# A change to a kernel

A Trainium2 kernel in Tile. Each change is traced through the code before it is run; then its result is given, and at the end why.

## The inputs

From the reference program:

~~~python
kernel_name = 'mk_decoder_preln_d1_seqx_r4_f9f6ab'
~~~

The reference program's inputs, by name, type and shape:

~~~text
x: float32 [8, 256, 256]
ctx_1024: float32 [8, 256, 256]
L0_attn_Wq: float32 [256, 256]
L0_attn_bq: float32 [256]
L0_attn_Wk: float32 [256, 256]
L0_attn_bk: float32 [256]
L0_attn_Wv: float32 [256, 256]
L0_attn_bv: float32 [256]
L0_attn_Wo: float32 [256, 256]
L0_attn_bo: float32 [256]
L0_xattn_Wq: float32 [256, 256]
L0_xattn_Wk: float32 [256, 256]
L0_xattn_Wv: float32 [256, 256]
L0_xattn_Wfc: float32 [256, 256]
L0_ffn_gamma: float32 [256]
L0_ffn_beta: float32 [256]
L0_ffn_Wg: float32 [8, 256]
L0_ffn_W1: float32 [8, 256, 1024]
L0_ffn_b1: float32 [8, 1024]
L0_ffn_W2: float32 [8, 1024, 256]
L0_ffn_b2: float32 [8, 256]
~~~

## The kernel

This version passes the check below. Parts that the changes do not touch are left out, as marked.

~~~python
from contextlib import ExitStack
import concourse.bass as bass
import concourse.tile as tile
from concourse import mybir
from concourse.masks import make_identity, make_upper_triangular
from concourse._compat import with_exitstack
F32 = mybir.dt.float32
I32 = mybir.dt.int32
U32 = mybir.dt.uint32
BF16 = mybir.dt.bfloat16
AF = mybir.ActivationFunctionType
ALU = mybir.AluOpType
AX = mybir.AxisListType
ET = mybir.EngineType
P = 128
HEAD_DIM = 16
LN_EPS = 1e-5
NORM_EPS = 1e-6
L2_EPS = 1e-12
GATE_EPS = 1e-9
CLAMPED = "the list is made on the chip and clamped to this range"
ORDERED = mybir.DependencyInfo(mybir.DependencyClass.NoSync, mybir.DependencyReason.SCHED_ONLY)
WRITTEN = mybir.DependencyInfo(mybir.DependencyClass.Sync, mybir.DependencyReason.DATA)
# ... lines 24 to 49 left out
):
    nc = tc.nc
    ctx.enter_context(tc.manual_schedule(engines={ET.PE, ET.SP, ET.DVE, ET.Activation}))
    B, S, D = x.shape
    E, _, F = w1.shape
    KD = D // P
    FC = F // P
    T = S // P
    NT = B * T
    H = P // HEAD_DIM
    VW = P + H
    NTOK = B * S
    CAP = NTOK
    NTILE = E * (CAP // P) + 1
    NSTEP = (2 * NTOK + E * (P - 1)) // P
    RA = B // 2
    NA = -(-(2 * RA * S - E * (P - 1)) // P)
    cpool = ctx.enter_context(tc.tile_pool(name="consts", bufs=1))
    dram = ctx.enter_context(tc.tile_pool(name="dram", bufs=1, space=bass.MemoryType.DRAM))
    w2pool = ctx.enter_context(tc.tile_pool(name="second", bufs=1))
    psum = ctx.enter_context(tc.tile_pool(name="psum", bufs=4, space=bass.MemoryType.PSUM))
    small = ctx.enter_context(tc.tile_pool(name="small", bufs=3))
    slots = dram.tile([NTILE, 2 * P], I32, name="slots")
    slot_rows = slots[:, :].rearrange("q (r c) -> (q r) c", c=2)
    rows_d = dram.tile([NTOK, D], F32, name="rows_d")
    out_rows = out.rearrange("b s d -> (b s) d")
    def ps(name):
        return psum.tile([P, 512], F32, tag="ps", name=name)
    def wide(name):
        return psum.tile([P, 512], F32, tag="wide", name=name)
    def const(name, shape, dtype=F32):
        return cpool.tile(shape, dtype, tag=name, name=name)
    def tokens(t, b):
        return t[S * b : S * (b + 1), :].rearrange("(s p) d -> p s d", p=P)
    x_rows = x.rearrange("b s d -> (b s) d")
    c_rows = cx.rearrange("b s d -> (b s) d")
    ident = const("ident", [P, P])
    make_identity(nc, ident)
    fpool = ctx.enter_context(tc.tile_pool(name="front", bufs=2))
    mpool = ctx.enter_context(tc.tile_pool(name="moe", bufs=2))
    def ft(tag, b, shape=None, bufs=2):
        return fpool.tile(shape or [P, T, D], F32, tag=tag, name=f"{tag}{b}", bufs=bufs)
    xs, cs = {}, {}
    def load(b):
        xs[b] = ft("x", b, bufs=4)
        cs[b] = ft("c", b, bufs=4)
        nc.sync.dma_start(xs[b], tokens(x_rows, b))
        (nc.sync if b else nc.scalar).dma_start(cs[b], tokens(c_rows, b))
    def weight_tile(name, n):
        return const(name, [P, KD, n])
    def fill(t, at, w, queue):
        queue.dma_start(t[:, :, at : at + w.shape[1]], w.rearrange("(k p) n -> p k n", p=P))
    load(0)
    zeros = const("zeros", [P, P])
    nc.vector.memset(zeros, 0.0)
    idle = ps("idle")
    for _ in range(8):
        nc.tensor.matmul(idle[:, 0:P], zeros, zeros, start=True, stop=True)
    mhalf = const("mhalf", [P, 2 * T])
    nc.gpsimd.memset(mhalf, -0.5)
    v_s = const("v", [P, T, KD, VW])
    nc.scalar.activation(
        v_s[:, :, :, P:VW], mhalf[:, 0:1, None, None].to_broadcast([P, T, KD, H]), AF.Exp,
        scale=0.0,
    )
    bq_c = const("bq_c", [P, KD])
    nc.gpsimd.dma_start(bq_c, bq.rearrange("(k p) -> p k", p=P))
    xwkv_s = weight_tile("xwkv_s", 2 * D)
    wq_s = weight_tile("wq_s", D)
    wkv_s = weight_tile("wkv_s", 2 * D)
    wo_s = weight_tile("wo_s", D)
    fill(xwkv_s, 0, xwk, nc.sync)
    fill(xwkv_s, D, xwv, nc.scalar)
    fill(wq_s, 0, wqT, nc.sync)
    fill(wkv_s, 0, wkT, nc.scalar)
    fill(wkv_s, D, wvT, nc.sync)
    bk_b = const("bk_b", [P, D])
    nc.gpsimd.dma_start(bk_b, bk.partition_broadcast(P))
    bv_b = const("bv_b", [P, D])
    nc.gpsimd.dma_start(bv_b, bv.partition_broadcast(P))
    load(1)
    n_b1 = E * FC
    n_rows = n_b1 + 2 * KD
    vrows = const("vrows", [n_rows, P])
    for i, v in enumerate((gamma, beta)):
        at = n_b1 + i * KD
        nc.gpsimd.dma_start(vrows[at : at + KD, :], v.rearrange("(k p) -> k p", p=P))
    nc.gpsimd.dma_start(vrows[0:n_b1, :], b1.rearrange("e (c p) -> (e c) p", p=P))
    bo_b = const("bo_b", [P, D])
    nc.gpsimd.dma_start(bo_b, bo.partition_broadcast(P))
    fill(wo_s, 0, woT, nc.sync)
    xwq_s = weight_tile("xwq_s", D)
    fill(xwq_s, 0, xwq, nc.sync)
    load(2)
    xwfc_s = weight_tile("xwfc_s", D)
    fill(xwfc_s, 0, xwfc, nc.sync)
    wg_s = weight_tile("wg_s", E)
    fill(wg_s, 0, wgT, nc.sync)
    headsx = const("headsx", [P, VW])
    triu = const("triu", [P, P])
# ... lines 150 to 157 left out
    before = const("before", [P, NT + 1, E], BF16)
    eye8 = const("eye8", [P, E])
    slot0 = const("slot0", [P, E])
    steps_f = const("steps_f", [1, NSTEP])
    upto = const("upto", [1, E, E])
    def iota_f(t, shape, pattern, base=0):
        ti = const(t.name + "_i", shape, I32)
        nc.gpsimd.iota(ti, pattern=pattern, base=base, channel_multiplier=0)
        nc.vector.tensor_copy(t, ti)
    def masks():
        blocks = [[-HEAD_DIM, H], [0, HEAD_DIM]]
        nc.gpsimd.memset(headsx[:, 0:P], 0.0)
        nc.gpsimd.affine_select(
            out=headsx[:, 0:P], in_=headsx[:, 0:P], compare_op=ALU.is_gt, fill=1.0,
            base=1 - HEAD_DIM, pattern=blocks, channel_multiplier=1,
        )
        nc.gpsimd.affine_select(
            out=headsx[:, 0:P], in_=headsx[:, 0:P], compare_op=ALU.is_ge, fill=0.0,
            base=0, pattern=blocks, channel_multiplier=1,
        )
        nc.vector.tensor_copy(
            headsx[:, P:VW], headsx[:, 0:P].rearrange("p (h c) -> p h c", c=HEAD_DIM)[:, :, 0]
        )
    def tables():
        make_upper_triangular(nc, triu, val=1.0, diag=False)
        nc.vector.tensor_copy(triu_h, triu)
        nc.gpsimd.memset(ones_h, 1.0)
        nc.gpsimd.memset(before[:, 0, :], 0.0)
        iota_f(eye8, [P, E], [[1, E]])
        nc.vector.tensor_scalar_mul(slot0, eye8, float(CAP))
        iota_f(steps_f, [1, NSTEP], [[1, NSTEP]])
        nc.vector.tensor_tensor(
            upto,
            eye8[0:1, :, None].to_broadcast([1, E, E]),
            eye8[0:1, None, :].to_broadcast([1, E, E]),
            ALU.is_ge,
        )
        nc.gpsimd.iota(
            pay[:, :, :, 0], pattern=[[P, NT], [0, 2]], base=0, channel_multiplier=1
        )
        nc.vector.tensor_copy(tok, pay[:, 0:T, 0, 0])
        iota_f(back, [P, P], [[-1, P]], P - 1)
        for t in range(T):
            nc.vector.tensor_tensor(
                tok_e[:, t],
                eye8[:, :, None].to_broadcast([P, E, E]),
                eye8[:, None, :].to_broadcast([P, E, E]),
                ALU.is_equal,
            )
            nc.vector.tensor_scalar_mul(tok_e[:, t], tok_e[:, t], tok[:, t : t + 1])
    def empty_slots():
        nc.gpsimd.memset(pads, 0)
        nc.gpsimd.memset(spare, 0)
        nc.gpsimd.iota(pads[:, :, 0], pattern=[[1, P]], base=0, channel_multiplier=0)
        nc.sync.dma_start(slots[0 : NTILE - 1, :], pads[:, :, :].rearrange("p r c -> p (r c)"))
        nc.sync.dma_start(
            slots[NTILE - 1 : NTILE, :], pads[0:1, :, :].rearrange("p r c -> p (r c)")
        )
# ... lines 216 to 220 left out
    def vector_columns():
        p = ps("pv")
        nc.tensor.transpose(p[:, 0:n_rows], vrows, ident[0:n_rows, 0:n_rows])
        nc.vector.tensor_copy(vcols, p[:, 0:n_rows])
    def query_bias():
        nc.vector.tensor_scalar_add(bq1, bq_c, 1.0)
        nc.vector.tensor_scalar_mul(bqn, bq_c, -1.0)
    gwg = const("gwg", [P, KD, E])
    glog = const("glog", [P, E])
    beta_w = const("beta_w", [P, KD, P])
    def gate_weights():
        for k in range(KD):
            nc.vector.tensor_scalar_mul(gwg[:, k, :], wg_s[:, k, :], gamma_c[:, k : k + 1])
            nc.vector.tensor_copy(
                beta_w[:, k, :], beta_c[:, k : k + 1].to_broadcast([P, P])
            )
    def gate_row():
        p = ps("pglog")
        for k in range(KD):
            nc.tensor.matmul(
                p[:, 0:E], beta_w[:, k, :], wg_s[:, k, :], start=(k == 0), stop=(k == KD - 1)
            )
        nc.vector.tensor_copy(glog, p[:, 0:E])
    behind = []
    def in_turn(ins):
        for name in behind:
            tc.add_manual_dep(ins.ins, name, ORDERED, reason="in the order of the source")
        behind[:] = [ins.ins.name]
    def stats(src, name):
        st = small.tile([P, T, 6], F32, tag="st", name=f"st_{name}")
        mv = small.tile([P, T, 2], F32, tag="mv", name=f"mv_{name}")
        for t in range(T):
            nc.vector.bn_stats(st[:, t, :], src[:, t, :])
            nc.vector.bn_aggr(mv[:, t, :], st[:, t, :])
        return mv
    def inverse_root(dst, src):
        n = src.shape[1]
        in_turn(nc.gpsimd.tensor_tensor(dst, src, mhalf[:, 0:n], ALU.pow))
    def norm_apply(dst, src, mv, rs):
        for t in range(T):
            nc.vector.tensor_scalar(
                dst[:, t, :], src[:, t, :], mv[:, t, 0:1], rs[:, t : t + 1],
                op0=ALU.subtract, op1=ALU.mult,
            )
    def norm_root(src, name):
        mv = stats(src, name)
        ve = small.tile([P, T], F32, tag="ve", name=f"ve_{name}")
        nc.vector.tensor_scalar_add(ve, mv[:, :, 1], LN_EPS)
        rs = small.tile([P, T], F32, tag="rs", name=f"rs_{name}")
        inverse_root(rs, ve)
        return mv, rs
    def inverse_length(ss, name):
        n = small.tile([P, T], F32, tag="l2n", name=f"l2n_{name}")
        in_turn(nc.gpsimd.tensor_scalar_max(n, ss, L2_EPS * L2_EPS))
        r = small.tile([P, T], F32, tag="l2r", name=f"l2r_{name}")
        inverse_root(r, n)
        return r
    def turned(src, name):
        p = ps(name)
        for k in range(KD):
            for t in range(T):
                at = k * S + t * P
                nc.tensor.transpose(p[:, at : at + P], src[:, t, k * P : (k + 1) * P], ident)
        return p.rearrange("p (k s) -> p k s", k=KD)
    def project(p, srcT, w, width, t):
        for k in range(KD):
            nc.tensor.matmul(
                p[:, 0:width], srcT[:, k, t * P : (t + 1) * P], w[:, k, 0:width],
                start=(k == 0), stop=(k == KD - 1),
            )
    def halves(p):
        return p.rearrange("p (t d) -> p t d", t=T)
    def first_stats(st):
        b = st["b"]
        st["n1"] = norm_root(xs[b], f"a{b}")
    def first_norm(st):
        b = st["b"]
        mv, rs = st["n1"]
        off = small.tile([P, T], F32, tag="off", name=f"off{b}")
        nc.vector.scalar_tensor_tensor(off, mv[:, :, 0], -1.0, rs, op0=ALU.mult, op1=ALU.mult)
        st["h"] = ft("h1", b, bufs=1)
        for t in range(T):
            nc.scalar.activation(
                st["h"][:, t, :], xs[b][:, t, :], AF.Identity,
                bias=off[:, t : t + 1], scale=rs[:, t : t + 1],
            )
    def residual(st):
        b = st["b"]
        in_turn(nc.gpsimd.tensor_tensor(
            xs[b], xs[b], bo_b[:, None, :].to_broadcast([P, T, D]), ALU.add
        ))
    def turn_context(st):
        b = st["b"]
        st["cT"] = ft("cT", b, [P, KD, S], bufs=1)
        nc.scalar.copy(st["cT"], turned(cs[b], f"ptc{b}"))
    def turn_normed(st):
        b = st["b"]
        st["hT"] = ft("hT", b, [P, KD, S], bufs=1)
        nc.scalar.copy(st["hT"], turned(st["h"], f"pth{b}"))
    def context(st, t):
# ... lines 321 to 323 left out
        if t == 0:
            st["ssk"] = small.tile([P, T], F32, tag="ssk", name=f"ssk{b}")
            st["vx"] = ft("tmp", f"vx{b}", bufs=2)
            st["prod"] = ft("prod", b, bufs=1)
        junk = fpool.tile([P, D], BF16, tag="junk", name=f"junkk{b}{t}", bufs=1)
# ... lines 329 to 333 left out
        if t + 1 == T:
            st["rn"] = inverse_length(st["ssk"], f"k{b}")
    def queries(st):
        b = st["b"]
        p = st["pq"] = ps(f"pq{b}").rearrange("p (m s) -> p m s", m=KD)
# ... lines 339 to 349 left out
        nc.scalar.activation(ex, ex, AF.Exp, scale=-1.0)
    def lift_queries(st):
        st["qT"] = ft("qT", st["b"], [P, KD, S])
        for m in range(KD):
            nc.vector.scalar_tensor_tensor(
                st["qT"][:, m, :], st["pq"][:, m, :], bq1[:, m : m + 1], st["exq"][:, m, :],
                op0=ALU.add, op1=ALU.max,
            )
    def keys(st, t):
        b = st["b"]
        p = wide(f"pkv{b}_{t}")
# ... lines 361 to 369 left out
        )
    def key_powers(st):
        ex = st["exk"] = ft("tmp", f"exk{st['b']}", bufs=2)
        nc.scalar.activation(ex, st["k"], AF.Relu, scale=-1.0)
        nc.scalar.activation(ex, ex, AF.Exp, scale=-1.0)
    def lift_keys(st):
        nc.vector.scalar_tensor_tensor(
            st["k"], st["k"], 1.0, st["exk"], op0=ALU.add, op1=ALU.max
        )
    def state(st):
        b = st["b"]
        whole = st["pstate"] = ps(f"pstate{b}")
# ... lines 382 to 392 left out
    def context_sum(st):
        b = st["b"]
        p = st["pstate"][:, KD * VW : KD * VW + KD]
        for m in range(KD):
            for t in range(T):
                nc.tensor.matmul(
                    p[:, m : m + 1], st["prod"][:, t, m * P : (m + 1) * P], st["rn"][:, t : t + 1],
                    start=(t == 0), stop=(t == T - 1),
                )
        st["kv"] = small.tile([P, KD], F32, tag="kvc", name=f"kvc{b}")
        nc.vector.tensor_copy(st["kv"], p)
    def attend(st):
        b = st["b"]
        st["o"] = ft("o", b, bufs=1)
        st["pat"] = []
        for t in range(T):
            p = ps(f"pat{b}_{t}")[:, 0 : KD * VW].rearrange("p (m c) -> p m c", m=KD)
            st["pat"].append(p)
            for m in range(KD):
                nc.tensor.matmul(
                    p[:, m, :], st["qT"][:, m, t * P : (t + 1) * P], st["kvz"][:, m, :],
                    start=True, stop=True,
                )
    def attended(st):
        b = st["b"]
        for t, p in enumerate(st["pat"]):
            den = small.tile([P, KD, H], F32, tag="den", name=f"den{b}_{t}")
            nc.vector.tensor_scalar_add(den, p[:, :, P:VW], NORM_EPS)
            nc.vector.reciprocal(den, den)
            nc.vector.tensor_tensor(
                st["o"][:, t, :].rearrange("p (m h c) -> p m h c", m=KD, h=H),
                p[:, :, 0:P].rearrange("p m (h c) -> p m h c", h=H),
                den[:, :, :, None].to_broadcast([P, KD, H, HEAD_DIM]),
                ALU.mult,
            )
    def turn_attended(st):
        b = st["b"]
        st["oT"] = ft("turned", f"oT{b}", [P, KD, S])
        nc.scalar.copy(st["oT"], turned(st["o"], f"pto{b}"))
    def attention_out(st):
        b = st["b"]
        p = st["po"] = halves(ps(f"po{b}"))
        for t in range(T):
            project(p[:, t, :], st["oT"], wo_s, D, t)
    def second_stats(st):
        b = st["b"]
        st["x1"] = ft("x1", b, bufs=1)
        nc.vector.tensor_tensor(st["x1"], st["po"], xs[b], ALU.add)
        st["n2"] = norm_root(st["x1"], f"b{b}")
    def second_norm(st):
        b = st["b"]
        st["h2"] = ft("h2", b, bufs=1)
        norm_apply(st["h2"], st["x1"], *st["n2"])
    def add_context(st, drain=False):
        b = st["b"]
        st["xc"] = ft("xc", b)
        if drain:
            nc.vector.tensor_tensor(st["xc"], st["x1"], cs[b], ALU.add)
        else:
            in_turn(nc.gpsimd.tensor_tensor(st["xc"], st["x1"], cs[b], ALU.add))
    def turn_second(st):
        b = st["b"]
        st["x2T"] = ft("turned", f"x2T{b}", [P, KD, S])
        nc.scalar.copy(st["x2T"], turned(st["h2"], f"pt2{b}"))
    def cross_queries(st):
        b = st["b"]
        p = halves(ps(f"pq2{b}"))
        for t in range(T):
            project(p[:, t, :], st["x2T"], xwq_s, D, t)
        st["q2"] = ft("q2", b, bufs=1)
        nc.scalar.copy(st["q2"], p)
        ss = small.tile([P, T], F32, tag="ssq", name=f"ssq{b}")
        junk = fpool.tile([P, D], BF16, tag="junk", name=f"junkq{b}", bufs=1)
        for t in range(T):
            nc.scalar.activation(junk, p[:, t, :], AF.Square, accum_out=ss[:, t : t + 1])
        st["rq"] = inverse_length(ss, f"q{b}")
    def turn_queries(st):
        b = st["b"]
        p = turned(st["q2"], f"ptq{b}")
        st["q2T"] = ft("turned", f"q2T{b}", [P, KD, S])
        for m in range(KD):
            nc.scalar.activation(
                st["q2T"][:, m, :], p[:, m, :], AF.Copy, scale=st["kv"][:, m : m + 1]
            )
    def cross_out(st):
        b = st["b"]
        p = halves(ps(f"pfc{b}"))
        for t in range(T):
            project(p[:, t, :], st["q2T"], xwfc_s, D, t)
        x2 = st["x2"] = ft("x2", b)
        for t in range(T):
            nc.vector.scalar_tensor_tensor(
                x2[:, t, :], p[:, t, :], st["rq"][:, t : t + 1], st["xc"][:, t, :],
                op0=ALU.mult, op1=ALU.add,
            )
        mv = stats(x2, f"c{b}")
        ve = small.tile([P, 2, T], F32, tag="ve2", name=f"ve2_{b}")
        nc.vector.tensor_scalar(
            ve[:, 0, :], mv[:, :, 1], 1.0 + LN_EPS, LN_EPS * LN_EPS, op0=ALU.mult, op1=ALU.add
        )
        nc.vector.tensor_scalar_add(ve[:, 1, :], mv[:, :, 1], LN_EPS)
        rs = small.tile([P, 2, T], F32, tag="rs2", name=f"rs2_{b}")
        inverse_root(rs.rearrange("p a t -> p (a t)"), ve.rearrange("p a t -> p (a t)"))
        st["n4"] = mv, rs
    def last_norms(st):
        b = st["b"]
        mv, rs = st["n4"]
        st["h4"] = ft("h4", b, bufs=1)
        norm_apply(st["h4"], st["x2"], mv, rs[:, 0, :])
        nc.sync.dma_start(tokens(rows_d, b), st["h4"])
        sb = st["sb"] = small.tile([P, 2, T], F32, tag="sb", name=f"sb{b}")
        nc.vector.tensor_scalar_add(sb[:, 0, :], rs[:, 1, :], 1.0)
        nc.vector.scalar_tensor_tensor(
            sb[:, 1, :], mv[:, :, 0], -1.0, rs[:, 1, :], op0=ALU.mult, op1=ALU.mult
        )
    def base(st):
        b = st["b"]
        x3 = st["x2"]
        for t in range(T):
            nc.scalar.activation(
                x3[:, t, :], x3[:, t, :], AF.Identity,
                bias=st["sb"][:, 1, t : t + 1], scale=st["sb"][:, 0, t : t + 1],
            )
        bases.append(nc.sync.dma_start(tokens(out_rows, b), x3).ins.name)
    def turn_last(st):
        b = st["b"]
        st["h4T"] = ft("turned", f"h4T{b}", [P, KD, S])
        nc.scalar.copy(st["h4T"], turned(st["h4"], f"pt4{b}"))
    puts, bases, sums = [], [], []
    def named(st):
        def new(name, shape, dtype=F32):
            t = st[name] = small.tile(shape, dtype, tag=name, name=f"{name}{st['b']}")
            return t
        return new
    def logits(st):
        b = st["b"]
        p = st["plog"] = ps(f"plog{b}")[:, 0 : T * E].rearrange("p (t e) -> p t e", e=E)
        for t in range(T):
            project(p[:, t, :], st["h4T"], gwg, E, t)
    def choose(st):
        new = named(st)
        at = st["b"] * T
        lg = new("lg", [P, T, E])
        nc.vector.tensor_tensor(
# ... lines 537 to 556 left out
        for t in range(T):
            nc.vector.tensor_tensor(
                before[:, at + t + 1, :], before[:, at + t, :], both[:, t, :], ALU.add
            )
    def powers(st, beside_gelu):
        ex = st["ex"]
        if not beside_gelu:
            nc.scalar.activation(ex, ex, AF.Exp)
            return
        th = named(st)("th", [P, T, E])
        nc.scalar.activation(th, ex, AF.Tanh, scale=0.5)
        nc.vector.tensor_scalar(ex, th, -1.0, 1.0, op0=ALU.mult, op1=ALU.add)
        nc.vector.reciprocal(ex, ex)
        nc.vector.scalar_tensor_tensor(ex, th, 1.0, ex, op0=ALU.add, op1=ALU.mult)
    def gates(st):
        new = named(st)
        at = st["b"] * T
        ex = st["ex"]
        sums = new("sums", [P, 2, T])
        nc.vector.tensor_reduce(sums[:, 0, :], ex, axis=AX.X, op=ALU.add)
        nc.vector.tensor_reduce(sums[:, 1, :], ex[:, :, 0:2], axis=AX.X, op=ALU.add)
        nc.vector.scalar_tensor_tensor(
# ... lines 579 to 587 left out
    def rank(st):
        b = st["b"]
        at = b * T
        p = st["prank"] = ps(f"prank{b}")[:, 0 : T * E]
        nc.tensor.matmul(
            p, ones_h, before[:, at : at + T, :].rearrange("p t e -> p (t e)"),
            start=True, stop=False,
        )
        nc.tensor.matmul(
            p, triu_h, st["both"].rearrange("p t e -> p (t e)"), start=False, stop=True
        )
    def without(st):
        free = small.tile([P, T, E], BF16, tag="free", name="free")
# ... lines 601 to 609 left out
        st["at"] = mpool.tile([P, T, E, P], BF16, tag="w1", name="at", bufs=3)
        st["free"] = free
    def spread(st, t):
        nc.vector.tensor_tensor(
            st["at"][:, t],
            back[:, None, :].to_broadcast([P, E, P]),
            st["free"][:, t, :, None].to_broadcast([P, E, P]),
            ALU.is_equal,
        )
    def fill_spare(st):
        p = ps("pspare")
        for t in range(T):
            for e in range(E):
                nc.tensor.matmul(
                    p[0:E, 0:P], tok_e[:, t, e, :], st["at"][:, t, e, :],
                    start=(t == 0 and e == 0), stop=(t == T - 1 and e == E - 1),
                )
        nc.vector.tensor_copy(spare[:, :, 0], p[0:E, 0:P])
        nc.sync.dma_start(
            slots[0 : NTILE - 1, :].rearrange("(e q) c -> e q c", e=E)[:, 0, :],
            spare.rearrange("e r c -> e (r c)"),
        )
    def place(st):
        new = named(st)
        at = st["b"] * T
        hot = st["hot"]
        slot = new("slot", [P, T, E])
# ... lines 637 to 642 left out
        nc.vector.tensor_tensor(
            hot, hot, slot[:, :, None, :].to_broadcast([P, T, 2, E]), ALU.mult
        )
        pos = new("pos", [P, T, 2])
# ... lines 647 to 649 left out
    def put(st, *ts):
        at, posi = st["b"] * T, st["posi"]
        earlier = list(behind)
        behind.clear()
        for t in ts or range(T):
            for c in range(2):
                ins = nc.gpsimd.indirect_dma_start(
                    out=slot_rows,
                    out_offset=bass.IndirectOffsetOnAxis(ap=posi[:, t, c : c + 1], axis=0),
                    in_=pay[:, at + t, c, :], in_offset=None,
                ).ins
                tc.declare_no_dep(
                    ins, group="slots", reason="every token and choice has a slot of its own"
                )
                tc.add_to_no_dep_group("slots", ins)
                for name in earlier:
                    tc.add_manual_dep(ins, name, ORDERED, reason="in the order of the source")
                puts.append(ins.name)
                behind.append(ins.name)
    w2_s = w2pool.tile([P, E, FC, D], F32, tag="w2", name="w2_s")
    w2_flat = w2_s.rearrange("p e c d -> p (e c d)")
    w1_rows = w1.rearrange("e d f -> (e d) f")
    b2_flat = b2.rearrange("e d -> (e d)")
    def load_second(e):
        nc.sync.dma_start(w2_s[:, e], w2[e].rearrange("(c p) d -> p c d", p=P))
    def plan_steps(name, after_row, n, tiles_of):
        def new(what, shape, dtype=F32):
            return const(f"{what}_{name}", shape, dtype)
        pc = ps(f"pcount_{name}")
        nc.tensor.matmul(
            pc[:, 0:E], ones_h, before[:, (after_row + 1) * T, :], start=True, stop=True
        )
        tiles, first = tiles_of(pc[0:1, 0:E], new)
        ends = new("ends", [1, E])
        running(ends, tiles, new("cum", [1, E, E]))
        past = new("past", [1, n, E])
        nc.vector.tensor_tensor(
            past,
            steps_f[:, 0:n, None].to_broadcast([1, n, E]),
            ends[:, None, :].to_broadcast([1, n, E]),
            ALU.is_ge,
        )
        lists = new("lists", [1, 2, n])
        nc.vector.tensor_reduce(lists[:, 0, :], past, axis=AX.X, op=ALU.add)
        jump = new("jump", [1, E])
        nc.vector.tensor_scalar(jump, tiles, -1.0, float(CAP // P), op0=ALU.mult, op1=ALU.add)
        if first is not None:
            nc.vector.tensor_tensor(jump, jump, first, ALU.subtract)
            nc.vector.tensor_tensor(
                jump[:, 0 : E - 1], jump[:, 0 : E - 1], first[:, 1:E], ALU.add
            )
        nc.vector.tensor_tensor(past, past, jump[:, None, :].to_broadcast([1, n, E]), ALU.mult)
        nc.vector.tensor_reduce(lists[:, 1, :], past, axis=AX.X, op=ALU.add)
        if first is None:
            nc.vector.tensor_tensor(lists[:, 1, :], lists[:, 1, :], steps_f[:, 0:n], ALU.add)
        else:
            nc.vector.scalar_tensor_tensor(
                lists[:, 1, :], lists[:, 1, :], first[:, 0:1], steps_f[:, 0:n],
                op0=ALU.add, op1=ALU.add,
            )
        nc.vector.tensor_scalar_min(lists[:, 1, :], lists[:, 1, :], float(NTILE - 1))
        nc.vector.tensor_scalar_min(lists[:, 0, :], lists[:, 0, :], float(E - 1))
        if first is not None:
            nc.vector.tensor_tensor(total, ends[:, E - 1 : E], upto_a, ALU.add)
        plan = new("plan", [1, 2, n], I32)
        nc.vector.tensor_copy(plan, lists)
        return plan
    def running(dst, src, cum):
        nc.vector.tensor_tensor(cum, upto, src[:, None, :].to_broadcast([1, E, E]), ALU.mult)
        nc.vector.tensor_reduce(dst, cum, axis=AX.X, op=ALU.add)
    def in_tiles(count, extra, new, name):
        whole = new(f"{name}_i", [1, E], I32)
        nc.vector.tensor_scalar_add(whole, count, float(extra))
        nc.vector.tensor_single_scalar(whole, whole, 7, op=ALU.logical_shift_right)
        t = new(f"{name}_f", [1, E])
        nc.vector.tensor_copy(t, whole)
        return t
    used = const("used", [1, E])
    total = const("total", [1, 1], I32)
    upto_a = const("upto_a", [1, 1])
    nc.vector.memset(upto_a, float(NA))
    def full_tiles(count, new):
        full = in_tiles(count, 0, new, "full")
        nc_ends = new("fends", [1, E])
        running(nc_ends, full, new("fcum", [1, E, E]))
        nc.vector.tensor_tensor(used, full, nc_ends, ALU.subtract)
        nc.vector.tensor_scalar(used, used, float(NA), 0.0, op0=ALU.add, op1=ALU.max)
        nc.vector.tensor_tensor(used, used, full, ALU.min)
        return used, None
    def other_tiles(count, new):
        tiles = in_tiles(count, P - 1, new, "all")
        nc.vector.tensor_tensor(tiles, tiles, used, ALU.subtract)
        return tiles, used
    def said(s, which, engine):
        top = (E, NTILE)[which] - 1
        plan, at = (plans["a"], s) if s < NA else (plans["b"], s - NA)
        return nc.values_load(
            plan[0:1, which, at : at + 1], engines=[engine], min_val=0, max_val=top,
            skip_runtime_bounds_check_because=CLAMPED,
        )
    done = []
    plans, ids, xgs, w1s, b2s, ready, hidden, summed = ({} for _ in range(8))
    def fetch_slots(s):
        q_sp = said(s, 1, ET.SP)
        ids[s] = mpool.tile([P, 2], I32, tag="ids", name=f"ids{s}", bufs=16)
        got = nc.sync.dma_start(ids[s], slot_rows[bass.ds(q_sp * P, P), :])
        if s in (0, NA):
            for name in puts[0 : RA * T * 2] if s == 0 else puts:
                tc.add_manual_dep(got.ins, name, WRITTEN, reason="all slots are written")
    lent = {}
    def own(kind, s, make):
        if s < SURE:
            return make()
        if kind not in lent:
            lent[kind] = make()
        return lent[kind]
    def fetch_weights(s):
        e_sp = said(s, 0, ET.SP)
        w1s[s] = own(
            "w1", s, lambda: mpool.tile([P, KD, F], F32, tag="w1", name=f"w1_{s}", bufs=3)
        )
        nc.sync.dma_start(
            w1s[s], w1_rows[bass.ds(e_sp * D, D), :].rearrange("(k p) f -> p k f", p=P)
        )
        b2s[s] = own(
            "b2", s, lambda: mpool.tile([P, D], F32, tag="b2", name=f"b2_{s}", bufs=3)
        )
        nc.sync.dma_start(b2s[s], b2_flat[bass.ds(e_sp * D, D)].partition_broadcast(P))
    def reach(s):
        return RA * S if s < NA else NTOK
    def gather(s):
        xgs[s] = mpool.tile([P, D], F32, tag="xg", name=f"xg{s}", bufs=6)
        in_turn(nc.gpsimd.indirect_dma_start(
            out=xgs[s][:, :], out_offset=None, in_=rows_d[0 : reach(s), :],
            in_offset=bass.IndirectOffsetOnAxis(ap=ids[s][:, 0:1], axis=0),
        ))
    def turn(s):
        p = own("pt", s, lambda: ps(f"pt_{s}"))
        xg = xgs.pop(s)
        for k in range(KD):
            nc.tensor.transpose(p[:, k * P : (k + 1) * P], xg[:, k * P : (k + 1) * P], ident)
        ready[s] = own("xgT", s, lambda: mpool.tile([P, KD, P], F32, tag="xgT", name=f"xgT{s}"))
        for k in range(KD):
            nc.vector.tensor_scalar(
                ready[s][:, k, :], p[:, k * P : (k + 1) * P],
                gamma_c[:, k : k + 1], beta_c[:, k : k + 1], op0=ALU.mult, op1=ALU.add,
            )
    CHUNKS = [c for pair in zip(range(FC // 2), range(FC // 2, FC)) for c in pair]
    def hidden_tiles(s):
        if s < SURE:
            hT = mpool.tile([P, FC, P], F32, tag="hT", name=f"hT{s}")
            return [hT[:, c, :] for c in range(FC)]
        pair = [ft("x", f"hT{s}{i}", [P, FC // 2, P], bufs=4) for i in range(2)]
        return [pair[c // (FC // 2)][:, c % (FC // 2), :] for c in range(FC)]
    def first_chunk(s, c):
        if c == CHUNKS[0]:
            hT = own("hT", s, lambda: hidden_tiles(s))
            p = own("ph", s, lambda: [
                wide(f"ph_{s}_{i}").rearrange("p (c n) -> p c n", n=P) for i in range(2)
            ])
            hidden[s] = hT, p, said(s, 0, ET.Activation)
        hT, p, e_act = hidden[s]
        half, at = divmod(c, FC // 2)
        p = p[half][:, at, :]
        for k in range(KD):
            nc.tensor.matmul(
                p, w1s[s][:, k, c * P : (c + 1) * P], ready[s][:, k, :],
                start=(k == 0), stop=(k == KD - 1),
            )
        nc.scalar.activation(
            hT[c], p, AF.Gelu_apprx_tanh,
            bias=vcols[:, bass.ds(e_act * FC + c, 1)],
        )
    def second_chunk(s, c):
        if c == CHUNKS[0]:
            summed[s] = own("py", s, lambda: ps(f"py_{s}")), said(s, 0, ET.PE)
        p, e_pe = summed[s]
        nc.tensor.matmul(
            p[:, 0:D], hidden[s][0][c], w2_flat[:, bass.ds((e_pe * FC + c) * D, D)],
            start=(c == CHUNKS[0]), stop=(c == CHUNKS[-1]),
        )
    def add_out(s):
        p, _ = summed.pop(s)
        del hidden[s]
        y = mpool.tile([P, D], F32, tag="y", name=f"y{s}")
        nc.vector.tensor_tensor(y, p[:, 0:D], b2s.pop(s), ALU.add)
        yg = mpool.tile([P, D], F32, tag="yg", name=f"yg{s}", bufs=3)
        nc.scalar.activation(yg, y, AF.Copy, scale=ids[s][:, 1:2].bitcast(F32))
        add = nc.gpsimd.indirect_dma_start(
            out=out_rows[0 : reach(s), :],
            out_offset=bass.IndirectOffsetOnAxis(ap=ids.pop(s)[:, 0:1], axis=0),
            in_=yg[:, :], in_offset=None, compute_op=ALU.add,
        )
        in_turn(add)
        sums.append(add.ins.name)
    SURE = NSTEP - 3
    SLOTS, ROWS, WEIGHTS = 5, 3, 2
    def steps(first, last):
        got = max(NA, first + ROWS)
        for s in range(first, last + 1):
            if s + WEIGHTS < last and s > first:
                fetch_weights(s + WEIGHTS)
            while 5 <= s and got <= min(s + SLOTS, last - 1):
                fetch_slots(got)
                got += 1
            if s + ROWS < last:
                gather(s + ROWS)
            for j, c in enumerate(CHUNKS):
                if s == SURE - 1 and j == 2:
                    seldom()
                took = 0.0
                if s < last:
                    first_chunk(s, c)
                    took += 0.44
                if s > first:
                    second_chunk(s - 1, c)
                    took += 0.43
                if j == FC - 3 and s + 1 < last:
                    turn(s + 1)
                    took += 0.22
                if j + 1 < FC:
                    yield took
            if s > first:
                add_out(s - 1)
            done.append(s)
            yield took
    def seldom():
        n_steps = nc.values_load(
            total[0:1, 0:1], min_val=0, max_val=NSTEP,
            skip_runtime_bounds_check_because=CLAMPED,
        )
        with tc.If(n_steps > SURE):
            for s in range(SURE, NSTEP):
                fetch_slots(s)
            for s in range(SURE, NSTEP):
                gather(s)
            for s in range(SURE, NSTEP):
                fetch_weights(s)
                turn(s)
                for c in CHUNKS:
                    first_chunk(s, c)
                for c in CHUNKS:
                    second_chunk(s, c)
                add_out(s)
    work = steps(0, SURE)
    def meanwhile(us):
        while us > 0.2:
            took = next(work, None)
            if took is None:
                return
            us -= took
    def step_end():
        at = len(done)
        while len(done) == at:
            next(work)
    rows = [{"b": b} for b in range(B)]
    def run(stage, b, *args):
        if 0 <= b < B:
            stage(rows[b], *args)
    seconds = [[], [0], [1, 2], [3, 4], [5, 6], [7], [], []]
    run(first_stats, 0)
    run(turn_context, 0)
    run(first_norm, 0)
    query_bias()
    run(context, 0, 0)
    run(turn_normed, 0)
    run(context, 0, 1)
    run(first_stats, 1)
    run(queries, 0)
    run(residual, 0)
    run(lift_queries, 0)
    run(first_norm, 1)
    run(keys, 0, 0)
    run(keys, 0, 1)
    run(turn_normed, 1)
    run(key_powers, 0)
    vector_columns()
    run(queries, 1)
    masks()
    tables()
    empty_slots()
    run(lift_keys, 0)
    run(turn_context, 1)
    load(3)
    for i in range(1, B):
        if i > 1:
            run(turn_context, i)
            run(turn_normed, i)
        run(choose, i - 3)
        run(state, i - 1)
        run(turn_second, i - 2)
        run(powers, i - 3, False)
        run(add_context, i - 2)
        if i == 4:
            put(rows[0], 0)
        run(gates, i - 3)
        if i > 1:
            run(first_stats, i + 1)
            run(queries, i)
        run(residual, i)
        run(cross_queries, i - 2)
        run(context_sum, i - 1)
        if i > 1:
            run(lift_queries, i)
        run(rank, i - 3)
        run(attend, i - 1)
        if i == 3:
            without(rows[0])
        run(place, i - 3)
        if i > 3:
            run(put, i - 3)
        if i > 1:
            run(first_norm, i + 1)
        run(attended, i - 1)
        if i - 3 == RA - 1:
            plans["a"] = plan_steps("a", RA - 1, NA, full_tiles)
            for s in range(3):
                fetch_slots(s)
        if i - 3 == RA:
            for s in range(3, NA):
                fetch_slots(s)
        if i == 1:
            run(lift_queries, 1)
            run(first_stats, 2)
            run(first_norm, 2)
        run(turn_queries, i - 2)
        run(keys, i, 0)
        if i == 2:
            gate_row()
        if i == 3:
            spread(rows[0], 0)
        run(cross_out, i - 2)
        if i == B - 1:
            gather(0)
            gather(1)
        run(turn_attended, i - 1)
        run(keys, i, 1)
        run(key_powers, i)
        if i == 3:
            spread(rows[0], 1)
        run(last_norms, i - 2)
        if i == 4:
            put(rows[0], 1)
        run(attention_out, i - 1)
        run(second_stats, i - 1)
        run(lift_keys, i)
        run(base, i - 2)
        run(context, i, 0)
        run(turn_last, i - 2)
        if i == 3:
            fill_spare(rows[0])
        run(second_norm, i - 1)
        run(context, i, 1)
        if i == 1:
            gate_weights()
        run(logits, i - 2)
        if i + 3 < B:
            load(i + 3)
        for e in seconds[i]:
            load_second(e)
        if i - 3 == RA - 1:
            fetch_weights(0)
    gather(2)
    p, q = B - 2, B - 1
    run(choose, p - 1)
    run(state, q)
    run(turn_second, p)
    run(powers, p - 1, True)
    run(gates, p - 1)
    turn(0)
    fetch_weights(1)
    run(rank, p - 1)
    run(cross_queries, p)
    run(context_sum, q)
    meanwhile(0.8)
    run(attend, q)
    run(place, p - 1)
    run(put, p - 1)
    run(attended, q)
    run(add_context, p, True)
    run(turn_queries, p)
    meanwhile(1.7)
    run(cross_out, p)
    run(turn_attended, q)
    meanwhile(0.8)
    run(attention_out, q)
    run(last_norms, p)
    run(second_stats, q)
    fetch_weights(2)
    meanwhile(2.5)
    run(turn_last, p)
    run(base, p)
    meanwhile(0.8)
    run(second_norm, q)
    run(logits, p)
    run(turn_second, q)
    run(choose, p)
    run(powers, p, True)
    meanwhile(1.7)
    run(cross_queries, q)
# ... lines 1050 to 1052 left out
    run(put, p)
    run(add_context, q, True)
    meanwhile(1.7)
    run(turn_queries, q)
# ... lines 1057 to 1064 left out
    run(choose, q)
    run(powers, q, True)
    run(gates, q)
    meanwhile(3.5)
    run(rank, q)
    run(place, q)
    run(put, q)
    step_end()
    plans["b"] = plan_steps("b", B - 1, NSTEP - NA, other_tiles)
    meanwhile(1e6)
    nc_last = nc.gpsimd.memset(mhalf, 0.0)
    tc.add_manual_dep(nc_last.ins, sums[-1], WRITTEN, reason="the last rows are added")
_A, _X, _F = "L0_attn_", "L0_xattn_", "L0_ffn_"
_INS = [
    ("x", False), ("ctx_1024", False),
    (_A + "Wq", True), (_A + "bq", False), (_A + "Wk", True), (_A + "bk", False),
    (_A + "Wv", True), (_A + "bv", False), (_A + "Wo", True), (_A + "bo", False),
    (_X + "Wq", False), (_X + "Wk", False), (_X + "Wv", False), (_X + "Wfc", False),
    (_F + "gamma", False), (_F + "beta", False), (_F + "Wg", True),
    (_F + "W1", False), (_F + "b1", False), (_F + "W2", False), (_F + "b2", False),
]
def kernel(**inputs):
# ... lines 1087 to 1091 left out
    for name, turned in _INS:
        a = _np.asarray(inputs[name])
        a = _np.ascontiguousarray(a.T if turned else a)
        arrays[f"in_{name}_dram"] = a
        args.append(
            nc.dram_tensor(
# ... lines 1098 to 1101 left out
    args.append(nc.dram_tensor("out_0_dram", shape, F32, kind="ExternalOutput").ap())
    with tile.TileContext(nc) as tc:
        decoder_kernel(tc, *args)
    r = _run(nc, [arrays], core_ids=[0])
    return r.results[0]["out_0_dram"]
~~~

## The check

Each version is built for the chip and then run in the instruction-level simulator with its race detector on. The run must end, and the outputs must be finite and agree with the reference within bounds. A version can fail by a data race, a semaphore race, a deadlock, NaN or inf, wrong values, a read of memory that it has not written, or a refusal by the build. The simulator fills memory that was never written with NaN and refuses most reads of bytes that still belong to an earlier tile. Tile gives a tile its slot at its first write; tiles of one tag take their slots in the order in which the code first writes them, while other ready work may be reordered; a deadlock over slots is found when the kernel is built. The race detector takes semaphore waits and drains, with what follows from them, as order. Queue order serves between TensorE's matmuls and transposes, except in the row-tile case below; on another engine it does not order a compute instruction's write after an earlier compute instruction's read, whatever the distance. It also counts as data races, when nothing orders them, two engines on one PSUM bank and 32-partition quadrant, reads included; two matmuls from different row tiles of one tiling mode into one bank and quadrant; and two Pool instructions in which different Q7 cores both read or both write the same 16 partitions, the cores being counted from each operand's start partition. A wait on an engine's compute instruction covers its earlier compute instructions. Most reads of SBUF or PSUM bytes last written under another tensor's name are refused, padding included.

## Change 1, to the kernel above

~~~diff
--- before.py
+++ after.py
@@ -102,9 +102,11 @@
     load(0)
     zeros = const("zeros", [P, P])
     nc.vector.memset(zeros, 0.0)
-    idle = ps("idle")
-    for _ in range(8):
-        nc.tensor.matmul(idle[:, 0:P], zeros, zeros, start=True, stop=True)
+    def idle(n):
+        p = ps("idle")
+        for _ in range(n):
+            nc.tensor.matmul(p[:, 0:P], zeros, zeros, start=True, stop=True)
+    idle(8)
     mhalf = const("mhalf", [P, 2 * T])
     nc.gpsimd.memset(mhalf, -0.5)
     v_s = const("v", [P, T, KD, VW])
@@ -518,7 +520,7 @@
         b = st["b"]
         st["h4T"] = ft("turned", f"h4T{b}", [P, KD, S])
         nc.scalar.copy(st["h4T"], turned(st["h4"], f"pt4{b}"))
-    puts, bases, sums = [], [], []
+    puts, bases = [], []
     def named(st):
         def new(name, shape, dtype=F32):
             t = st[name] = small.tile(shape, dtype, tag=name, name=f"{name}{st['b']}")
@@ -680,6 +682,7 @@
             pc[:, 0:E], ones_h, before[:, (after_row + 1) * T, :], start=True, stop=True
         )
         tiles, first = tiles_of(pc[0:1, 0:E], new)
+        yield
         ends = new("ends", [1, E])
         running(ends, tiles, new("cum", [1, E, E]))
         past = new("past", [1, n, E])
@@ -691,6 +694,7 @@
         )
         lists = new("lists", [1, 2, n])
         nc.vector.tensor_reduce(lists[:, 0, :], past, axis=AX.X, op=ALU.add)
+        yield
         jump = new("jump", [1, E])
         nc.vector.tensor_scalar(jump, tiles, -1.0, float(CAP // P), op0=ALU.mult, op1=ALU.add)
         if first is not None:
@@ -713,7 +717,7 @@
             nc.vector.tensor_tensor(total, ends[:, E - 1 : E], upto_a, ALU.add)
         plan = new("plan", [1, 2, n], I32)
         nc.vector.tensor_copy(plan, lists)
-        return plan
+        plans[name] = plan
     def running(dst, src, cum):
         nc.vector.tensor_tensor(cum, upto, src[:, None, :].to_broadcast([1, E, E]), ALU.mult)
         nc.vector.tensor_reduce(dst, cum, axis=AX.X, op=ALU.add)
@@ -748,7 +752,8 @@
             skip_runtime_bounds_check_because=CLAMPED,
         )
     done = []
-    plans, ids, xgs, w1s, b2s, ready, hidden, summed = ({} for _ in range(8))
+    plans, ids, xgs, w1s, b2s, ready, hidden, summed, ygs = ({} for _ in range(9))
+    late = const("late", [P, 3, D])
     def fetch_slots(s):
         q_sp = said(s, 1, ET.SP)
         ids[s] = mpool.tile([P, 2], I32, tag="ids", name=f"ids{s}", bufs=16)
@@ -765,16 +770,24 @@
         return lent[kind]
     def fetch_weights(s):
         e_sp = said(s, 0, ET.SP)
-        w1s[s] = own(
-            "w1", s, lambda: mpool.tile([P, KD, F], F32, tag="w1", name=f"w1_{s}", bufs=3)
-        )
-        nc.sync.dma_start(
-            w1s[s], w1_rows[bass.ds(e_sp * D, D), :].rearrange("(k p) f -> p k f", p=P)
-        )
-        b2s[s] = own(
-            "b2", s, lambda: mpool.tile([P, D], F32, tag="b2", name=f"b2_{s}", bufs=3)
-        )
+        b2s[s] = bo_b
+        if s < SURE:
+            w1s[s] = mpool.tile([P, KD, F], F32, tag="w1", name=f"w1_{s}", bufs=3)
+            b2s[s] = mpool.tile([P, D], F32, tag="b2", name=f"b2_{s}", bufs=3)
+        w = w1_rows[bass.ds(e_sp * D, D), :].rearrange("(k p) f -> p k f", p=P)
+        if s < SURE:
+            nc.sync.dma_start(w1s[s], w)
+        else:
+            w1s[s] = wkv_s, xwkv_s
+            for i, half in enumerate(w1s[s]):
+                at = i * (F // 2)
+                nc.sync.dma_start(half[:, :, 0 : F // 2], w[:, :, at : at + F // 2])
         nc.sync.dma_start(b2s[s], b2_flat[bass.ds(e_sp * D, D)].partition_broadcast(P))
+    def first_weights(s, k, c):
+        if s < SURE:
+            return w1s[s][:, k, c * P : (c + 1) * P]
+        half, at = divmod(c, FC // 2)
+        return w1s[s][half][:, k, at * P : (at + 1) * P]
     def reach(s):
         return RA * S if s < NA else NTOK
     def gather(s):
@@ -788,7 +801,9 @@
         xg = xgs.pop(s)
         for k in range(KD):
             nc.tensor.transpose(p[:, k * P : (k + 1) * P], xg[:, k * P : (k + 1) * P], ident)
-        ready[s] = own("xgT", s, lambda: mpool.tile([P, KD, P], F32, tag="xgT", name=f"xgT{s}"))
+        ready[s] = bv_b.rearrange("p (k q) -> p k q", k=KD)
+        if s < SURE:
+            ready[s] = mpool.tile([P, KD, P], F32, tag="xgT", name=f"xgT{s}")
         for k in range(KD):
             nc.vector.tensor_scalar(
                 ready[s][:, k, :], p[:, k * P : (k + 1) * P],
@@ -813,7 +828,7 @@
         p = p[half][:, at, :]
         for k in range(KD):
             nc.tensor.matmul(
-                p, w1s[s][:, k, c * P : (c + 1) * P], ready[s][:, k, :],
+                p, first_weights(s, k, c), ready[s][:, k, :],
                 start=(k == 0), stop=(k == KD - 1),
             )
         nc.scalar.activation(
@@ -828,21 +843,28 @@
             p[:, 0:D], hidden[s][0][c], w2_flat[:, bass.ds((e_pe * FC + c) * D, D)],
             start=(c == CHUNKS[0]), stop=(c == CHUNKS[-1]),
         )
-    def add_out(s):
+    def gate_of(s):
+        return ids[s][:, 1:2].bitcast(F32)
+    def scale_bias(s):
+        nc.scalar.activation(b2s[s], b2s[s], AF.Copy, scale=gate_of(s))
+    def sum_out(s):
         p, _ = summed.pop(s)
         del hidden[s]
-        y = mpool.tile([P, D], F32, tag="y", name=f"y{s}")
-        nc.vector.tensor_tensor(y, p[:, 0:D], b2s.pop(s), ALU.add)
-        yg = mpool.tile([P, D], F32, tag="yg", name=f"yg{s}", bufs=3)
-        nc.scalar.activation(yg, y, AF.Copy, scale=ids[s][:, 1:2].bitcast(F32))
-        add = nc.gpsimd.indirect_dma_start(
+        if s < SURE:
+            ygs[s] = mpool.tile([P, D], F32, tag="yg", name=f"yg{s}", bufs=3)
+        nc.vector.scalar_tensor_tensor(
+            ygs[s], p[:, 0:D], gate_of(s), b2s.pop(s), op0=ALU.mult, op1=ALU.add
+        )
+    def add_out(s):
+        in_turn(nc.gpsimd.indirect_dma_start(
             out=out_rows[0 : reach(s), :],
             out_offset=bass.IndirectOffsetOnAxis(ap=ids.pop(s)[:, 0:1], axis=0),
-            in_=yg[:, :], in_offset=None, compute_op=ALU.add,
-        )
-        in_turn(add)
-        sums.append(add.ins.name)
+            in_=ygs.pop(s), in_offset=None, compute_op=ALU.add,
+        ))
     SURE = NSTEP - 3
+    FORK = SURE - 4
+    for s in range(SURE, NSTEP):
+        ygs[s] = late[:, s - SURE, :]
     SLOTS, ROWS, WEIGHTS = 5, 3, 2
     def steps(first, last):
         got = max(NA, first + ROWS)
@@ -854,43 +876,56 @@
                 got += 1
             if s + ROWS < last:
                 gather(s + ROWS)
+            rare = SURE + s - FORK
+            if SURE <= rare + 4 < NSTEP:
+                fetch_slots(rare + 4)
+            if SURE <= rare + 3 < NSTEP:
+                gather(rare + 3)
+            if s == FORK - 2:
+                nc.vector.memset(late, 0.0)
+            seconds_at = 0
             for j, c in enumerate(CHUNKS):
-                if s == SURE - 1 and j == 2:
+                if s == FORK and j == 2:
                     seldom()
+                if j == 3 and SURE <= rare < NSTEP:
+                    add_out(rare)
                 took = 0.0
                 if s < last:
                     first_chunk(s, c)
                     took += 0.44
-                if s > first:
-                    second_chunk(s - 1, c)
-                    took += 0.43
+                for c in CHUNKS[seconds_at : seconds_at + (2 if s == last - 1 else 1)]:
+                    if s > first:
+                        second_chunk(s - 1, c)
+                        took += 0.43
+                    seconds_at += 1
+                if s > first and j == 1:
+                    scale_bias(s - 1)
+                if s > first and seconds_at == FC:
+                    seconds_at += 1
+                    sum_out(s - 1)
+                    add_out(s - 1)
                 if j == FC - 3 and s + 1 < last:
                     turn(s + 1)
                     took += 0.22
                 if j + 1 < FC:
                     yield took
-            if s > first:
-                add_out(s - 1)
             done.append(s)
             yield took
     def seldom():
         n_steps = nc.values_load(
-            total[0:1, 0:1], min_val=0, max_val=NSTEP,
-            skip_runtime_bounds_check_because=CLAMPED,
+            total[0:1, 0:1], engines=[ET.PE, ET.DVE, ET.Activation, ET.SP],
+            min_val=0, max_val=NSTEP, skip_runtime_bounds_check_because=CLAMPED,
         )
         with tc.If(n_steps > SURE):
-            for s in range(SURE, NSTEP):
-                fetch_slots(s)
-            for s in range(SURE, NSTEP):
-                gather(s)
             for s in range(SURE, NSTEP):
                 fetch_weights(s)
                 turn(s)
+                scale_bias(s)
                 for c in CHUNKS:
                     first_chunk(s, c)
                 for c in CHUNKS:
                     second_chunk(s, c)
-                add_out(s)
+                sum_out(s)
     work = steps(0, SURE)
     def meanwhile(us):
         while us > 0.2:
@@ -924,17 +959,38 @@
     run(turn_normed, 1)
     run(key_powers, 0)
     vector_columns()
+    run(turn_context, 1)
     run(queries, 1)
     masks()
     tables()
     empty_slots()
     run(lift_keys, 0)
-    run(turn_context, 1)
     load(3)
-    for i in range(1, B):
-        if i > 1:
-            run(turn_context, i)
-            run(turn_normed, i)
+    run(state, 0)
+    run(lift_queries, 1)
+    run(keys, 1, 0)
+    run(context_sum, 0)
+    run(attend, 0)
+    run(residual, 1)
+    run(attended, 0)
+    run(keys, 1, 1)
+    run(first_stats, 2)
+    run(turn_attended, 0)
+    run(context, 1, 0)
+    run(key_powers, 1)
+    run(first_norm, 2)
+    run(attention_out, 0)
+    run(second_stats, 0)
+    run(lift_keys, 1)
+    run(context, 1, 1)
+    run(second_norm, 0)
+    gate_weights()
+    load(4)
+    for e in seconds[1]:
+        load_second(e)
+    for i in range(2, B):
+        run(turn_context, i)
+        run(turn_normed, i)
         run(choose, i - 3)
         run(state, i - 1)
         run(turn_second, i - 2)
@@ -943,14 +999,12 @@
         if i == 4:
             put(rows[0], 0)
         run(gates, i - 3)
-        if i > 1:
-            run(first_stats, i + 1)
-            run(queries, i)
+        run(first_stats, i + 1)
+        run(queries, i)
         run(residual, i)
         run(cross_queries, i - 2)
         run(context_sum, i - 1)
-        if i > 1:
-            run(lift_queries, i)
+        run(lift_queries, i)
         run(rank, i - 3)
         run(attend, i - 1)
         if i == 3:
@@ -958,20 +1012,14 @@
         run(place, i - 3)
         if i > 3:
             run(put, i - 3)
-        if i > 1:
-            run(first_norm, i + 1)
+        run(first_norm, i + 1)
         run(attended, i - 1)
         if i - 3 == RA - 1:
-            plans["a"] = plan_steps("a", RA - 1, NA, full_tiles)
-            for s in range(3):
-                fetch_slots(s)
+            plan = plan_steps("a", RA - 1, NA, full_tiles)
+            next(plan)
         if i - 3 == RA:
             for s in range(3, NA):
                 fetch_slots(s)
-        if i == 1:
-            run(lift_queries, 1)
-            run(first_stats, 2)
-            run(first_norm, 2)
         run(turn_queries, i - 2)
         run(keys, i, 0)
         if i == 2:
@@ -982,12 +1030,19 @@
         if i == B - 1:
             gather(0)
             gather(1)
+        if i - 3 == RA - 1:
+            next(plan)
         run(turn_attended, i - 1)
         run(keys, i, 1)
         run(key_powers, i)
         if i == 3:
             spread(rows[0], 1)
         run(last_norms, i - 2)
+        if i - 3 == RA - 1:
+            for _ in plan:
+                pass
+            for s in range(3):
+                fetch_slots(s)
         if i == 4:
             put(rows[0], 1)
         run(attention_out, i - 1)
@@ -1000,8 +1055,6 @@
             fill_spare(rows[0])
         run(second_norm, i - 1)
         run(context, i, 1)
-        if i == 1:
-            gate_weights()
         run(logits, i - 2)
         if i + 3 < B:
             load(i + 3)
@@ -1070,10 +1123,9 @@
     run(place, q)
     run(put, q)
     step_end()
-    plans["b"] = plan_steps("b", B - 1, NSTEP - NA, other_tiles)
+    for _ in plan_steps("b", B - 1, NSTEP - NA, other_tiles):
+        pass
     meanwhile(1e6)
-    nc_last = nc.gpsimd.memset(mhalf, 0.0)
-    tc.add_manual_dep(nc_last.ins, sums[-1], WRITTEN, reason="the last rows are added")
 _A, _X, _F = "L0_attn_", "L0_xattn_", "L0_ffn_"
 _INS = [
     ("x", False), ("ctx_1024", False),
~~~

### Trace

1. The diff in order:
   - `idle` becomes a function; it uses one `ps` bank and is called once.
   - `sums` goes.
   - `plan_steps` becomes a generator with two yields and stores `plans[name]`.
   - `ygs` and `late` [P,3,D] are new.
   - `fetch_weights`: rare steps load into `wkv_s`, `xwkv_s` and `bo_b`; `first_weights` picks the half.
   - `turn`: rare steps write `bv_b`.
   - `add_out` splits into `scale_bias`, `sum_out` and `add_out`; tag `y` goes.
   - `steps` fetches, gathers and adds the rare steps outside the branch, which moves to `FORK`; the last-but-one step doubles its second chunks.
   - `seldom` loads its count on four engines.
   - `turn_context(1)` moves up and pass i=1 is unrolled in another order.
   - Plan "a" is built in three parts.
   - The closing memset and its wait go.

2. Sizes. KD·S = 512 and two `wide` tiles hold FC chunks of 128, so D=256, T=2, FC=8, F=1024. `seconds` has eight lists, so B=8 and E=8. NSTEP = (4096+1016)//128 = 39, NA = 9, SURE = 36, FORK = 32.

3. Do the rare indices line up? `rare = 36 + s - 32`. `fetch_slots(rare + 4)` fires at s=28,29,30 for 36,37,38. `gather(rare + 3)` fires at s=29,30,31 for the same three. `seldom()` runs at s=32, j=2. `add_out(rare)` runs at s=32,33,34, j=3, the first one right after the branch. Each of the three is fetched, gathered and added once. Plan "b" has 30 entries, so index 38-9=29 is its last. The regular loop fetches step 9 from s=5 out of plan "b", so the plan precedes s=28.

4. Can the extra gathers fill `xg` (bufs=6)? First writes near the end run 31, 32, 36, 33, 37, 34, 38, 35. At s=31, when 38 is written, 32,33,34,36,37 are live: six with 38. At s=32 `gather(35)` needs a sixth slot beside 33,34,36,37,38; xg32 was read by `turn(32)` at s=31, j=5. That is six, with no need for anything later in the program. For `ids` (bufs=16), about seven regular plus three rare are live.

5. What do the rare adds put out when the branch is skipped? `nc.vector.memset(late, 0.0)` at s=30 precedes every read. Steps past the end of the list are clamped to tile NTILE-1, which `empty_slots` fills with rows 0..127 and gate 0. The add is zero to 128 distinct rows, all within bounds. With n_steps=37, step 36 gets its real sum and 37, 38 get gate 0 inside the branch. Values hold either way.

6. Are the borrowed tiles the right shape and free? `wkv_s` and `xwkv_s` are [P,2,512], and F//2 = 512. For c=5, `divmod(5, 4)` gives half 1, at 1, columns 128..255 of `xwkv_s`, matching w1 columns 640..767. `bv_b` has 256 columns, viewed as [P,2,128]. `bo_b` is [P,256]. Their weight and bias uses belong to keys, context and residual of rows up to 7, all issued before s=32. Each is reused under its own tensor name, and Tile tracks WAR between the DMA or DVE write and earlier readers, including across the three branch trips. The exact readers in keys and context are left out.

7. PSUM in the branch: at s=32, j=2 the wide tiles of step 32 are live (2) and the branch takes `ph` (2), making four. Of `ps`, py_31 is open in its own bank, and pt and py of the branch make three. The accumulation of py_31 is in another bank from the branch's matmuls, so no start flag clears it.

8. Loop counting. Does the inner `for c` spoil the outer c? `first_chunk(s, c)` is called before the inner loop and c is rebound at the next j. Regular step s=10: one chunk per j, seconds_at=8 at j=7, then `sum_out(9)`, `add_out(9)`. s=35=last-1: two per j, 8 reached at j=3, set to 9, later slices empty, so one sum. s=36: one per j, sum at j=7. s=0: counters move, nothing is issued. `scale_bias(s - 1)` at j=1 comes before each sum.

9. Arithmetic: `p * gate + (b2 * gate)` equals the old `(p + b2) * gate`. The DVE operands are one PSUM tensor, a [P,1] SBUF scalar and an SBUF tensor. The Trainium skill allows at most one PSUM tensor input for VectorE, so this is legal. `ids` is popped only in `add_out`, after its last gate read. `in_=ygs.pop(s)` passes a whole tile where `yg[:, :]` stood; `dma_start(xs[b], ...)` accepts a tile, but the printed lines show no indirect call given one, so a small doubt remains.

10. Does the branch leave an engine out that it needs? Inside are SP loads, PE matmuls, DVE sums and ACT work, matching `engines=[ET.PE, ET.DVE, ET.Activation, ET.SP]`. Gathers and adds, the Pool work, are now outside. The Pool add reads `late`, written in the branch; Tile owns that dependency and treats the branch as one unit. How it is lowered for four engines is not printed.

11. The unrolled pass. Tag `tmp` (bufs=2): visible users are vx and exk, and the writer of exq is left out; if it shares the tag, the order is vx0, exq0, exk0, exq1, vx1, exk1, exq2. vx1 takes exk0's slot, whose read is `lift_keys(0)`, earlier. exk1 takes exq1's, read by `lift_queries(1)`, earlier. exq2 follows `context(1, 1)`. No cycle appears.

12. Other single-buffer tags there. cT1 is written after `context(0, 1)`. prod1 at `context(1, 0)` follows `context_sum(0)`. h1 of row 2 follows `turn_normed(1)`. `v_s` is overwritten by keys(1,·) after `state(0)` issued. On `ps`, pq1 is freed by `lift_queries(1)` before the two pat tiles, and pstate by `context_sum(0)`. `load(4)` waits for cs0, freed by `add_context(0)` in i=2; before that point no later SP work is needed, since rows 2 and 3 are already loaded. `residual(1)` follows `first_norm(1)`.

13. Plan "a" at i=6: part one reads the counts from PSUM before the yield, and `used` is a const. Part three sets `plans["a"]` before `fetch_slots(0..2)` and before `fetch_weights(0)` at the end of i=6. Steps 3 up and the gathers come at i=7.

14. The removed ending wait: the last accumulate has no later reader on chip, and Tile ends with a kernel-tail drain and barrier. `mhalf` is no longer overwritten, which affects no reader.

15. Space: `late` adds 3 KiB per partition and tag `y` frees 2 KiB, a net 1 KiB; the full total cannot be formed.

16. Weighing: no printed line yields a fault. The riskiest new access is the Pool add from `late` after the conditional writes; the earlier memset and Tile's tracked dependency on the branch close it. Remaining doubt lies in the four-engine branch and the whole-tile operand. The forecast is a pass.

Verdict before the run: it passes the check (chance of passing: 77 in 100).

### Result

The version deadlocked.

~~~text
DeadlockException: Deadlock detected!
Tile b2_34_4668 (needed by I-4670, InstDMACopy from kernel.py::785) is waiting for a slot of tag 'b2' of pool 'moe' (bufs=3); all of that tag's slots are held by b2_31_4440, b2_32_4519, b2_33_4599.
If the tiles on a line above must be live at the same time, raise bufs= for their tag or give some of them another tag.
  line 1155, in kernel: with tile.TileContext(nc) as tc:
~~~

## Trying a fix

The message says that `b2_34` finds all three `b2` slots held by `b2_31`, `b2_32` and `b2_33`. At s=32, `fetch_weights(34)` puts that load on the SP queue before `seldom()` at j=2. Its slot comes free only when `sum_out(31)` reads `b2_31`, at j=7. DVE reaches that sum, and PE the chunks it needs, only after the branch, and the branch also needs SP, which stands at the load: a cycle. Setting the branch off at `FORK` instead of `SURE - 1` did it, since s=35 fetched no weights. The repair has to take this load out from in front of the branch, or give it a free slot. Issuing it right behind the branch costs no space; a fourth `b2` buffer would cost 1 KiB per partition of a total that cannot be formed.

~~~diff
--- before.py
+++ after.py
@@ -870,5 +870,5 @@
         got = max(NA, first + ROWS)
         for s in range(first, last + 1):
-            if s + WEIGHTS < last and s > first:
+            if s + WEIGHTS < last and s not in (first, FORK):
                 fetch_weights(s + WEIGHTS)
             while 5 <= s and got <= min(s + SLOTS, last - 1):
@@ -888,4 +888,5 @@
                 if s == FORK and j == 2:
                     seldom()
+                    fetch_weights(s + WEIGHTS)
                 if j == 3 and SURE <= rare < NSTEP:
                     add_out(rare)
~~~

SP now enters the branch without waiting for `b2_31`. Behind it, the load of `b2_34` waits for `sum_out(31)`, which needs nothing later from SP, and the weights of step 34 still precede `first_chunk(34)`. Steps 33 and 35 keep the usual order, and no buffer is added. The rest of the risk is a second fault behind this one: the branch on four engines, the Pool adds from `late`, or the space total. A pass is likely. Chance of passing: 81 in 100.

The patched version passed the check.

The run confirms that no slot deadlock is left at build and that the check passes; the patched version was not run on a chip. The patch cures the fault. The `w1_34` load, which was outside the cycle, now also stands behind the branch. Adding a buffer where `fetch_weights` makes the `b2` tile is another place to mend.

## Why change 1 failed

What decides is that an in-order queue must not carry, in front of a branch that it shares with other engines, a wait for work those engines do behind it. The order comes from `tc.manual_schedule(engines={ET.PE, ET.SP, ET.DVE, ET.Activation})` and from the `If` being scheduled as one unit. Before the change, the last weight load outside the branch came from s=33, and the sum that freed its slot lay ahead of the branch.

On a chip. The build stops while the instructions are being ordered, so no program exists and nothing reaches a chip.

The trace in hindsight. No step counted the slots of tag `b2`. Step 4 counted them for `xg` and `ids` only, and step 7 counted the PSUM tags around the branch. Yet the pieces were on the page: step 3 put `seldom()` at "s=32, j=2", and step 8 put the sum at j=7 of the following trip. Step 10 stated that Tile treats the branch as one unit, but used it only for the Pool add from `late`. What was assumed is that regular prefetches stay clear of a branch moved from s=35 to s=32.

The check was short: see whether `if s + WEIGHTS < last and s > first` fires in the trip of the branch, and on which side of it the releasing read, `b2s.pop(s)` in `sum_out`, falls. `w1` has three slots too, but w1_31 is last read in s=31, before the branch.

Step 16's "no printed line yields a fault" is therefore false. The doubts of steps 9 and 16, the whole-tile operand and the four-engine branch, were not the fault: the patched version keeps both and passes.

To carry over. When a conditional block that spans several in-order engines is moved earlier in a software pipeline, check every prefetch issued before it on the queue of one of those engines: the read that frees its slot must not depend on work that one of them does behind the block. If it does, move the prefetch behind the block, move the read in front of it, or give the tag enough buffers.
